# A change to a kernel

A Trainium2 kernel in raw Bass. Each change is traced through the code before it is run; then its result is given, and at the end why.

## The inputs

From the reference program:

~~~python
kernel_name = 'mk_xattn_ffn_d1_seqx_r8_a8bc39'
~~~

The reference program's inputs, by name, type and shape:

~~~text
x: float32 [8, 128, 256]
ctx_2048: float32 [8, 128, 256]
L0_xattn_Wh: float32 [2, 128, 128]
L0_xattn_wg_w: float32 [256, 256]
L0_xattn_wo_w: float32 [256, 256]
L0_xattn_gn_gamma: float32 [256]
L0_xattn_gn_beta: float32 [256]
L0_ffn_gate_w: float32 [64, 256]
L0_ffn_w_gate_up: float32 [64, 352, 256]
L0_ffn_w_down: float32 [64, 256, 176]
L0_ffn_ws_gate_up: float32 [704, 256]
L0_ffn_ws_down: float32 [256, 352]
~~~

## The kernel

This version passes the check below. Parts that the changes do not touch are left out, as marked.

~~~python
import numpy as np
import concourse.bass as bass
from concourse import mybir
from contextlib import ExitStack
B, S, D = 8, 128, 256
N = B * S
H, HD = 2, 128
KD = D // 128
E, F, TOPK = 64, 176, 6
SF = 2 * F
SC = (128, 128, SF - 256)
SW = 128 * len(SC)
LN_EPS, GN_EPS, TOP_EPS = 1e-5, 1e-3, 1e-20
MAXE = N // 128
BLK = MAXE + 1
COLS = (MAXE - 1) * E
EXTRA = (N * TOPK) // 128
TILES = E + EXTRA
ROW = 272
F1, F2 = 128, F - 128
UG = 64
GUW = 2 * F1 + UG + F2
WROW = KD * GUW + D
R = 16
U = R
GRP = 8
XR = 8
YR = 8
NACC = 4
MC = 4
MW = B * D // MC
LOOK_X, LOOK_R = XR - 1, 3
X_HELD = 2
SORTED = B - 2
NEWTON = 2
SEED = float(0x5f3759df - 2 ** 31)
ZROWS = 8
STEPS = B + 5
RETIRE = 60
LATE_ACC = (1, 2, 0)
KEPT = B - 2
P_BANK, V_BANK, SCORE = (2, 3, 6, 7), (4, 5, 0, 2), (3, 6)
X_BANK, W_BANK = (0, 1, 0, 1), (0, 3, 0, 3)
HALF = 4 * S
def program(nc, x, ctxT, Wh, wg, wo, gam, bet, gw, wa, wb, wsg, wsd, cst, out):
    f32, i32, u32 = mybir.dt.float32, mybir.dt.int32, mybir.dt.uint32
    ALU, ACT, AX = mybir.AluOpType, mybir.ActivationFunctionType, mybir.AxisListType
    xs = nc.dram_tensor("x_slots", [E * N, ROW], f32).ap()
    xm = xs[0:128 * E, :].rearrange("(r e) c -> r e c", e=E)
    acc = [out] + [nc.dram_tensor(f"acc_{j}", [N + 128, D], f32).ap() for j in range(1, NACC)]
    lst_d = nc.dram_tensor("tile_list", [128, 2], i32).ap()
    with ExitStack() as ctx:
        def sb(name, shape, dt=f32):
            return ctx.enter_context(nc.sbuf_tensor(name, shape, dt))
        def sem(name):
            return ctx.enter_context(nc.semaphore(name))
        X = sb("X", [128, B, D])
        CT = sb("CT", [128, H, N])
        XN = sb("XN", [128, B, D])
        XNT = sb("XNT", [128, KD, N])
        PT = sb("PT", [128, H, N])
        HX = sb("HX", [128, B, ROW])
        HN, HID, HE, HW = HX[:, :, 0:D], HX[:, :, D], HX[:, :, D + 1:D + 1 + TOPK], HX[:, :, D + 1 + TOPK:D + 1 + 2 * TOPK]
        VXG = sb("VXG", [128, XR * ROW])
        V = VXG[:, 0:H * B * HD].rearrange("p (h b e) -> p h b e", h=H, b=B)
        XG = VXG[:, :].rearrange("p (g c) -> p g c", g=XR)
        XO = HX
        HT = CT
        WR = XN[:, :, :].rearrange("p b d -> p (b d)").rearrange("p (k n) -> p k n", k=KD)
        KEEP = XNT[:, :, :].rearrange("p k n -> p (k n)")[:, 0:(B - KEPT) * SW].rearrange("p (b c n) -> p b c n", b=B - KEPT, c=len(SC))
        SH = sb("SH", [128, KEPT, D])
        YN = PT[:, :, :].rearrange("p h n -> p (h n)").rearrange("p (b d) -> p b d", b=B)
        WH3 = sb("WH3", [128, 3 * H * HD])
        WH, WHT, WW = (WH3[:, j * H * HD:(j + 1) * H * HD].rearrange("p (h e) -> p h e", h=H) for j in range(3))
        WGS = sb("WGS", [128, 2 * KD * D + KD * 2 * SF])
        WGT = WGS[:, 0:KD * D].rearrange("p (k d) -> p k d", k=KD)
        WOT = WGS[:, KD * D:2 * KD * D].rearrange("p (k d) -> p k d", k=KD)
        WSG = WGS[:, 2 * KD * D:].rearrange("p (k f) -> p k f", k=KD)
        GWT = sb("GWT", [128, KD, E])
        WSD = sb("WSD", [128, len(SC), D])
        GAM = sb("GAM", [128, KD])
        BET = sb("BET", [128, KD])
        CST = sb("CST", [128, 512])
        IDN, TRI, MASK = CST[:, 0:128], CST[:, 128:256], CST[:, 256:512]
        ONE = sb("ONE", [128, 128])
        IOE = sb("IOE", [128, BLK * E])
        THR = sb("THR", [128, COLS])
        RANKS = sb("RANKS", [128, BLK * E])
        SPARE = sb("SPARE", [128, 3])
        PM64 = sb("PM64", [128, 1])
        PMIN = sb("PMIN", [128, 1])
        ZERO = sb("ZERO", [128, 512])
        PID = sb("PID", [128, B], i32)
        SHARE = sb("SHARE", [128, 4, TOPK])
        WT = sb("WT", [128, 4])
        SLOT = sb("SLOT", [128, B, TOPK], i32)
        ATB = sb("ATB", [128, 3 * H * S])
        AT, AT0, AT1 = (ATB[:, j * H * S:(j + 1) * H * S].rearrange("p (h s) -> p h s", h=H) for j in range(3))
        VAL = ATB[:, 0:BLK * E]
        DMP = WH3[:, 0:BLK * E]
        NHALF = sb("NHALF", [128, 1])
# ... lines 102 to 104 left out
        STG = sb("STG", [128, B, 6])
        MVG = sb("MVG", [128, B, 2])
        VE1 = sb("VE1", [128, B])
        VEG = sb("VEG", [128, B])
        VE2 = sb("VE2", [128, 1])
        RSG = sb("RSG", [128, B])
        NBG = sb("NBG", [128, B])
# ... lines 112 to 114 left out
        NH = sb("NH", [128, 1])
        NT = sb("NT", [128, 1], i32)
        NA = sb("NA", [128, 1])
        NY = sb("NY", [128, 1])
        ZG = sb("ZG", [128, 2, KD, 128])
        ZT = sb("ZT", [128, 2, KD, 128])
        NM = sb("NM", [128, 1])
        EX = sb("EX", [128, E])
        ZS = sb("ZS", [128, 1])
        TOP = sb("TOP", [128, 8])
        IDX = sb("IDX", [128, 8], u32)
        HP = sb("HP", [128, 8])
        HS = sb("HS", [128, 2, 8])
        TS = sb("TS", [128, 1])
        TD = sb("TD", [128, 1])
        RT = sb("RT", [128, 1])
        OH = sb("OH", [128, 2, TOPK, E])
        XI = OH[:, :, :, :].rearrange("p n j e -> p (n j e)")[:, 0:BLK * E]
        SEL = sb("SEL", [128, TOPK, E])
        RK = sb("RK", [128, TOPK])
        M = sb("M", [128, 2, E])
        MS = sb("MS", [128, B + 1, E])
        WARM = sb("WARM", [128, 1])
        SEX = sb("SEX", [128, SF])
        SSG = sb("SSG", [128, SF])
        SAC = sb("SAC", [128, SF])
        SACT = sb("SACT", [128, len(SC), 128])
        OVF = sb("OVF", [128, COLS])
        PRE = sb("PRE", [128, COLS])
        LE = sb("LE", [128, COLS])
        CNT = sb("CNT", [128, 1])
        LST = sb("LST", [128, 2], i32)
        XIR = sb("XIR", [128, U], i32)
        TT = sb("TT", [1, 2], i32)
        LROW = sb("LROW", [1, 256], i32)
        IDR = sb("IDR", [128, U], i32)
        YS = YN
        XT = sb("XT", [128, 2, KD, 128])
        SG = sb("SG", [128, 2, 2, 128])
        AC = sb("AC", [128, 2, 2, 128])
        WA = sb("WA", [128, R * WROW])
        WB = sb("WB", [128, R * D])
        SUM = [X[:, :, :].rearrange("p b d -> p (b d)"), CT[:, :, :].rearrange("p h n -> p (h n)"),
               XN[:, :, :].rearrange("p b d -> p (b d)"), WGS[:, 0:B * D]]
        ZROW = WA[:, (R - 3) * WROW:(R - 3) * WROW + ZROWS * ROW]
        RANK, ZB, WO, STB, LOGIT, GATE, UP, SDB = range(8)
        PS = ctx.enter_context(nc.psum_tensor("PS", [128, 8, 512], f32))
        ld = {n: sem("ld_" + n) for n in ("ctx0", "ctx1", "wh", "x0", "x1", "idn", "cst", "wg", "wo", "gb", "gw", "wsg", "wsd")}
        s_const, s_init = sem("s_const"), sem("s_init")
        s_wt, s_wtc, s_ww, s_wwc, s_p, s_pc, s_v, s_vc, s_xn, s_xt, s_xta, s_xtd = (
            sem(n) for n in ("s_wt", "s_wtc", "s_ww", "s_wwc", "s_p", "s_pc", "s_v", "s_vc", "s_xn", "s_xt", "s_xta", "s_xtd"))
        s_sc, s_a, s_wr, s_wrc, s_o = (sem(n) for n in ("s_sc", "s_a", "s_wr", "s_wrc", "s_o"))
        s_zt, s_zg, s_z, s_wo, s_x2, s_h, s_ht, s_htc = (
            sem(n) for n in ("s_zt", "s_zg", "s_z", "s_wo", "s_x2", "s_h", "s_ht", "s_htc"))
        s_lg, s_nm, s_ex, s_m, s_rk, s_slot = (sem(n) for n in ("s_lg", "s_nm", "s_ex", "s_m", "s_rk", "s_slot"))
        s_sgu, s_sex, s_sact, s_st, s_stc, s_sd, s_shc = (
            sem(n) for n in ("s_sgu", "s_sex", "s_sact", "s_st", "s_stc", "s_sd", "s_shc"))
        s_v1, s_r1, s_vg, s_rg, s_nb, s_yn, s_v2, s_r2 = (
            sem(n) for n in ("s_v1", "s_r1", "s_vg", "s_rg", "s_nb", "s_yn", "s_v2", "s_r2"))
        s_cnt, s_list, s_lstd, s_lrow = sem("s_cnt"), sem("s_list"), sem("s_lstd"), sem("s_lrow")
        s_tsc, s_ost, s_share = sem("s_tsc"), sem("s_ost"), sem("s_share")
        s_pos = [sem(f"s_pos{p}") for p in range(TOPK)]
        s_xi, s_xinit, s_wbz = sem("s_xi"), sem("s_xinit"), sem("s_wbz")
        s_dve = sem("s_dve")
        s_w = [sem(f"s_w{u}") for u in range(GRP)]
        s_g = [sem(f"s_g{u}") for u in range(XR)]
        s_og = [sem(f"s_og{u}") for u in range(XR)]
        s_acc = [sem(f"s_acc{u}") for u in range(NACC)]
        s_id, s_xr, s_xt2, s_gate, s_gu, s_sg, s_act, s_d, s_y = (
            sem(n) for n in ("m_id", "m_xr", "m_xt", "m_gate", "m_gu", "m_sg", "m_act", "m_d", "m_y"))
        s_fin, s_turn, s_xturn, s_sp = sem("s_fin"), sem("s_turn"), sem("s_xturn"), sem("s_sp")
        s_sum0, s_sum1, s_sum2, s_sum3 = ([sem(f"s_sum{j}_{c}") for c in range(MC)] for j in range(NACC))
        s_sum = sem("s_sum")
        s_mark, s_tail = sem("s_mark"), sem("s_tail")
        block = ctx.enter_context(nc.Block())
        def late_tiles(eng, T, tile, t=E):
            with eng.If(T > t):
                tile(t // U, t % U)
                if t + 1 < TILES - 1:
                    late_tiles(eng, T, tile, t + 1)
        def sums_of(j):
            return acc[j][0:N, :].rearrange("(b p) d -> p b d", p=128)
        def piece(j, c):
            return SUM[j][:, c * MW:(c + 1) * MW]
        def piece_rows(j, c):
            return piece(j, c).rearrange("p (b d) -> p b d", d=D), sums_of(j)[:, c * B // MC:(c + 1) * B // MC, :]
        def home(t):
            return t % NACC if t < RETIRE else LATE_ACC[(t - RETIRE) % len(LATE_ACC)]
        def on_home(t):
            return t // NACC if t < RETIRE else RETIRE // NACC + (t - RETIRE) // len(LATE_ACC)
        def tile_landed(eng, i, n):
            if not isinstance(i, int):
                ge(eng, s_acc[n % NACC], i * (16 * U // NACC) + 16 * (n // NACC + 1))
            elif i * U + n >= 0:
                eng.wait_ge(s_acc[home(i * U + n)], 16 * (on_home(i * U + n) + 1))
        def scattered(eng, K, j):
            if j in LATE_ACC:
                late = (K + (E - RETIRE + len(LATE_ACC) - 1 - LATE_ACC.index(j))) * 43 // 128
                eng.wait_ge(s_acc[j], late * 16 + 16 * (RETIRE // NACC))
            else:
                eng.wait_ge(s_acc[j], 16 * (RETIRE // NACC))
        def sum_in(eng, j, c, landed):
            here, rows = piece_rows(j, c)
            eng.dma_start(here, rows).then_inc(landed[c], 16)
        def ge(eng, s, v):
            if not isinstance(v, int) or v > 0:
                eng.wait_ge(s, v)
        def rows_loaded(eng, i, w):
            if isinstance(i, int) and i * U + w >= E:
                eng.wait_ge(s_og[w % XR], i * (16 * U // XR) + (16 * (w // XR + 1) - 16 * E // XR))
            else:
                eng.wait_ge(s_g[w % XR], i * (16 * U // XR) + 16 * (w // XR + 1))
        def slot_rows(i, w):
            return (XO if isinstance(i, int) and i * U + w >= E else XG)[:, w % XR, :]
        def heads_of(b):
            return PS[:, 4 + b // 2, (b % 2) * D:(b % 2 + 1) * D]
        @block.sync
        def _(sp):
            def x_in(half):
                sp.dma_start(X[:, 4 * half:4 * half + 4, :], x[:, 4 * half:4 * half + 4, :]).then_inc(ld[f"x{half}"], 16)
            def ctx_in(half):
                cols = slice(half * HALF, (half + 1) * HALF)
                sp.dma_start(CT[:, :, cols], ctxT[:, :, cols]).then_inc(ld[f"ctx{half}"], 16)
            sp.dma_start(WH, Wh).then_inc(ld["wh"], 16)
            sp.dma_start(IDN, cst[:, 0:128]).then_inc(ld["idn"], 16)
            ctx_in(0)
            x_in(0)
# ... lines 242 to 256 left out
            def shared_out(s):
                sp.wait_ge(s_shc, s + 1)
                sp.dma_start(acc[1][s * S:(s + 1) * S, :], SH[:, s, :]).then_inc(s_ost, 16)
            def load(u, e):
                big, rest = ((wa[e], wb[e]) if isinstance(e, int) else
                             (wa[bass.ds(e, 1)].rearrange("o p n -> (o p) n"), wb[bass.ds(e, 1)].rearrange("o p n -> (o p) n")))
                sp.dma_start(WA[:, u * WROW:(u + 1) * WROW], big).then_inc(s_w[u % GRP], 16)
                sp.dma_start(WB[0:F2, u * D:(u + 1) * D], rest).then_inc(s_w[u % GRP], 16)
            def load_next(i, u, e):
                sp.wait_ge(s_d, i * U + (u - R + 1))
                sp.sem_inc(s_sp)
                sp.wait_ge(s_w[u % GRP], i * (32 * U // GRP) + 32 * (u // GRP))
                sp.sem_inc(s_sp)
                load(u, e)
            sp.wait_ge(s_wbz, 1)
            for t in range(R):
                if t == R - 3:
                    sp.wait_ge(s_xinit, 17)
                ge(sp, s_w[t % GRP], 32 * (t // GRP))
                load(t, t)
            for j in range(1, NACC):
                first = KEPT if j == 1 else 0
                sp.dma_start(acc[j][first * S:N + 128, :].rearrange("(p r) d -> p r d", p=128),
                             ZERO[:, 0:D].unsqueeze(1).to_broadcast([128, BLK - first, D])).then_inc(s_init, 16)
            for i in range(4 + KEPT):
                if i < B:
                    sp.wait_ge(s_x2, i + 1)
                    sp.dma_start(out[i * S:(i + 1) * S, :], X[:, i, :]).then_inc(s_ost, 16)
                if i >= 5:
                    shared_out(i - 5)
            def x_first(t):
                if t < TOPK:
                    sp.wait_ge(s_pos[TOPK - 1 - t], 32)
                sp.dma_start(XG[:, t, :], xm[:, t, :]).then_inc(s_g[t], 16)
            sp.wait_ge(s_tsc, 16 * TOPK * SORTED)
            for t in range(4):
                x_first(t)
            shared_out(KEPT - 1)
            sp.wait_ge(s_list, 1)
            sp.dma_start(lst_d, LST[:]).then_inc(s_lstd, 16)
            for t in range(4, XR):
                x_first(t)
            sp.wait_ge(s_lstd, 16)
            sp.dma_start(LROW[:], lst_d.rearrange("(o t) c -> o (t c)", o=1)).then_inc(s_lrow, 16)
            T = sp.value_load(TT[0:1, 0:1], min_val=E, max_val=TILES - 1)
            K = sp.value_load(TT[0:1, 1:2], min_val=0, max_val=TILES - 1 - E)
            sp.wait_ge(s_lrow, 16)
            with sp.Fori(1, E // U) as i:
                for u in range(U):
                    load_next(i, u, i * U + u)
            def load_late(i, u):
                e = sp.value_load(LROW[0:1, bass.ds(i * (2 * U) + (2 * u + 1), 1)], min_val=0, max_val=E - 1)
                load_next(i, u, e)
            load_late(E // U, 0)
            late_tiles(sp, T, lambda i, u: load_late(i + (u + 1) // U, (u + 1) % U))
            scattered(sp, K, 3)
            for c in range(MC):
                if c >= 2:
                    sp.wait_ge(s_sum3[c - 2], 16)
                sum_in(sp, 3, c, s_sum3)
            for j, landed in ((2, s_sum2), (0, s_sum0), (1, s_sum1)):
                scattered(sp, K, j)
                for c in range(MC):
                    sum_in(sp, j, c, landed)
            for c in range(MC):
                here, rows = piece_rows(0, c)
                sp.wait_ge(s_sum, c + 1)
                sp.dma_start(rows, here).then_inc(s_fin, 16)
            sp.wait_ge(s_fin, 16 * MC)
        @block.gpsimd
        def _(pool):
            nc.gpsimd.memset(ZERO[:], 0.0).then_inc(s_init, 2)
            nc.gpsimd.memset(ONE[:], 1.0)
            nc.gpsimd.memset(MS[:, 0, :], 0.0)
            nc.gpsimd.memset(NHALF[:], -0.5)
            nc.gpsimd.memset(HP[:], -1.0)
            nc.gpsimd.memset(HX[:, :, D + 1 + 2 * TOPK:ROW], 0.0)
            nc.gpsimd.iota(PID[:], [[S, B]], base=0, channel_multiplier=1)
            nc.gpsimd.iota(RANKS[:], [[128, BLK], [0, E]], base=0, channel_multiplier=1,
                           allow_small_or_imprecise_dtypes=True)
            nc.gpsimd.iota(SPARE[:, 0:1], [[0, 1]], base=N, channel_multiplier=1,
                           allow_small_or_imprecise_dtypes=True)
            nc.gpsimd.iota(SPARE[:, 1:2], [[0, 1]], base=-N, channel_multiplier=-1,
                           allow_small_or_imprecise_dtypes=True)
            nc.gpsimd.iota(SPARE[:, 2:3], [[0, 1]], base=0, channel_multiplier=E,
                           allow_small_or_imprecise_dtypes=True)
            nc.gpsimd.iota(IOE[:], [[0, BLK], [1, E]], base=0, channel_multiplier=0,
                           allow_small_or_imprecise_dtypes=True)
            nc.gpsimd.iota(THR[:], [[128, MAXE - 1], [0, E]], base=128, channel_multiplier=0,
                           allow_small_or_imprecise_dtypes=True)
            nc.gpsimd.iota(PM64[:], [[0, 1]], base=-E, channel_multiplier=1,
                           allow_small_or_imprecise_dtypes=True).then_inc(s_init, 1)
            pool.wait_ge(s_init, 3)
            nc.gpsimd.tensor_scalar(PMIN[:], PM64[:], float(E), float(E), ALU.add, ALU.min).then_inc(s_const, 1)
# ... lines 351 to 356 left out
            def group_scale(g):
                c = slice(2 * g, 2 * g + 2)
                pool.wait_ge(s_vg, g + 1)
                nc.gpsimd.tensor_tensor(RSG[:, c], VEG[:, c], minus_half[:, 0:2], ALU.pow).then_inc(s_rg, 1)
            group_scale(0)
            for i in range(B + 2):
# ... lines 363 to 365 left out
                for j in range(TOPK):
                    if j == 2 and i == 2:
                        group_scale(3)
                    if j == 2 and i < NEWTON:
                        pool.wait_ge(s_v2, i + 1)
                        ge(pool, s_h, i)
                        nc.gpsimd.tensor_tensor(RS2[:], VE2[:], NHALF[:], ALU.pow).then_inc(s_r2, 1)
                    if 0 <= k < SORTED:
                        if j == 0:
                            if k == 0:
                                pool.wait_ge(s_xinit, 17)
                            pool.wait_ge(s_slot, k + 1)
                        pool.indirect_dma_start(xs, bass.IndirectOffsetOnAxis(ap=SLOT[:, k, j:j + 1], axis=0),
                                                HX[:, k, :], None).then_inc(s_tsc, 16)
            def sorted_rows(k, p):
                pool.indirect_dma_start(xs, bass.IndirectOffsetOnAxis(ap=SLOT[:, k, p:p + 1], axis=0),
                                        HX[:, k, :], None).then_inc(s_pos[p], 16)
            pool.wait_ge(s_slot, B - 1)
# ... lines 384 to 391 left out
            def gather(i, w):
                t = i * U
                pool.wait_ge(s_xi, t + (w - E + 1))
                if t + w >= E + XR:
                    pool.wait_ge(s_act, t + (w - XR + 1))
                pool.sem_inc(s_turn)
                pool.indirect_dma_start(XO[:, w % XR, :].bitcast(i32), None, xs.bitcast(i32),
                                        bass.IndirectOffsetOnAxis(ap=XIR[:, w % U:w % U + 1], axis=0)).then_inc(s_og[w % XR], 16)
            def step(i, u):
                t = i * U
                if isinstance(i, int) and i == 0 and u == 0:
                    pool.wait_ge(s_init, 3 + NACC * 16)
                    pool.wait_ge(s_ost, 16 * (B + KEPT))
                if isinstance(i, int) and i == 0 and u == U - XR:
                    pool.wait_ge(s_tsc, 16 * TOPK * SORTED)
                    for p in range(TOPK):
                        pool.wait_ge(s_pos[p], 32)
                if isinstance(i, int) and i == 0 and u >= U - XR:
                    gather(E // U, u - (U - XR))
                pool.wait_ge(s_id, t + (u + 1))
                pool.sem_inc(s_turn)
                pool.wait_ge(s_y, t + (u + 1))
                if isinstance(i, int):
                    j = home(t + u)
                    ge(pool, s_acc[j], 16 * on_home(t + u))
                else:
                    j = u % NACC
                    ge(pool, s_acc[j], i * (16 * U // NACC) + 16 * (u // NACC))
                pool.sem_inc(s_turn)
                pool.indirect_dma_start(acc[j],
                                        bass.IndirectOffsetOnAxis(ap=IDR[:, u:u + 1], axis=0),
                                        YS[:, u % YR, :], None, compute_op=ALU.add).then_inc(s_acc[j], 16)
            for u in range(U):
# ... lines 425 to 428 left out
            for u in range(U):
                step(E // U - 1, u)
            pool.wait_ge(s_list, 1)
            T = pool.value_load(TT[0:1, 0:1], min_val=E, max_val=TILES - 1)
            def late_step(i, u):
                step(i, u)
                if i * U + u + XR < TILES + LOOK_R:
                    with pool.If(T > i * U + (u + XR - LOOK_R)):
                        gather(i, u + XR)
# ... lines 438 to 441 left out
        def _(act):
            def product(j):
                act.wait_ge(s_p, j + 1)
                nc.scalar.copy(PT[:, j % 2, (j // 2) * HALF:(j // 2 + 1) * HALF], PS[:, P_BANK[j], :]).then_inc(s_pc, 1)
            def value(g):
                act.wait_ge(s_v, g + 1)
                nc.scalar.copy(V[:, :, 2 * g:2 * g + 2, :],
                               PS[:, V_BANK[g], :].rearrange("p (h b e) -> p h b e", h=H, b=2)).then_inc(s_vc, 1)
            def relu_gate(g):
                act.wait_ge(s_wr, g + 1)
                nc.scalar.activation(WR[:, g % 2, (g // 2) * HALF:(g // 2 + 1) * HALF], PS[:, W_BANK[g], :],
                                     ACT.Relu).then_inc(s_wrc, 1)
            def normalise(b):
                act.wait_ge(s_nb, b // 2 + 1)
                nc.scalar.activation(YN[:, b, :], heads_of(b), ACT.Identity,
                                     bias=NBG[:, b:b + 1], scale=RSG[:, b:b + 1]).then_inc(s_yn, 1)
            def affine(b):
                act.wait_ge(s_zt, b + 1)
                ge(act, s_z, b - 1)
                for k in range(KD):
                    last = nc.scalar.activation(ZG[:, b % 2, k, :], PS[:, ZB, k * 128:(k + 1) * 128], ACT.Identity,
                                                bias=BET[:, k:k + 1], scale=GAM[:, k:k + 1])
                last.then_inc(s_zg, 1)
            def rows_in(t, w):
                ge(act, s_xr, t + (w + 1))
                ge(act, s_gu, t + (w - 1))
                nc.scalar.copy(XT[:, w % 2, :, :],
                               PS[:, w % 2, 0:256].rearrange("p (k n) -> p k n", k=KD)).then_inc(s_xt2, 1)
            def hidden_shared(s):
                act.wait_ge(s_st, s + 1)
                if s < KEPT:
                    ge(act, s_sd, s)
                nc.scalar.copy(SACT[:] if s < KEPT else KEEP[:, s - KEPT, :, :],
                               PS[:, STB, 0:SW].rearrange("p (c n) -> p c n", c=len(SC))).then_inc(s_stc, 1)
# ... lines 476 to 535 left out
            def x_load(w, e):
                rows = xm[:, e, :] if isinstance(e, int) else xm[:, bass.ds(e, 1), :].rearrange("r o c -> r (o c)")
                act.dma_start(XG[:, w % XR, :], rows).then_inc(s_g[w % XR], 16)
            def silu(t, w):
                act.wait_ge(s_gate, t + (w + 1))
                ge(act, s_act, t + (w - 1))
                nc.scalar.activation(SG[:, w % 2, 0, :], PS[:, 2 + w % 2, 0:128], ACT.Silu)
                nc.scalar.activation(SG[0:F2, w % 2, 1, :], PS[0:F2, 2 + w % 2, 128:256], ACT.Silu).then_inc(s_sg, 1)
            def step(i, u):
                t = i * U
                silu(t, u + 1)
                if isinstance(i, int) and t + u == X_HELD:
                    act.wait_ge(s_tsc, 16 * TOPK * SORTED)
                    for p in range(TOPK):
                        act.wait_ge(s_pos[p], 32)
                    for w in range(XR, u + LOOK_X):
                        x_next(i, w)
                w = u + LOOK_X
                if not isinstance(i, int) or X_HELD + LOOK_X <= t + w < E:
                    x_next(i, w)
                finish_step(i, u)
            def x_next(i, w):
                t = i * U
                ge(act, s_act, t + (w - XR + 1))
                act.sem_inc(s_xturn)
                x_load(w, t + w)
            def late_step(i, u):
                silu(i * U, u + 1)
                finish_step(i, u)
            def finish_step(i, u):
                t = i * U
                rows_in(t, u + LOOK_R)
                act.wait_ge(s_d, t + (u + 1))
                tile_landed(act, i, u - YR)
                act.wait_ge(s_share, t + (u + 1))
                nc.scalar.activation(YS[:, u % YR, :], PS[:, 6 + u % 2, 0:D], ACT.Copy,
                                     scale=WT[:, u % 4:u % 4 + 1]).then_inc(s_y, 1)
# ... lines 573 to 580 left out
            for u in range(U):
                step(E // U - 1, u)
            act.wait_ge(s_list, 1)
            T = act.value_load(TT[0:1, 0:1], min_val=E, max_val=TILES - 1)
            late_tiles(act, T, late_step)
        @block.vector
        def _(dve):
            count = [0]
            def tick(ins):
                count[0] += 1
                ins.then_inc(s_dve, 1)
                return count[0]
            def need(n):
                dve.wait_ge(s_dve, n)
            def link(ins):
                need(tick(ins))
            v = nc.vector
            def x_stats(half):
                c = slice(4 * half, 4 * half + 4)
                dve.wait_ge(ld[f"x{half}"], 16)
                for b in range(4 * half, 4 * half + 4):
                    n = tick(v.bn_stats(ST1[:, b, :], X[:, b, :]))
                need(n)
                for b in range(4 * half, 4 * half + 4):
                    n = tick(v.bn_aggr(MV1[:, b, :], ST1[:, b, :]))
                need(n)
                v.tensor_scalar(VE1[:, c], MV1[:, c, 1], LN_EPS, None, ALU.add).then_inc(s_v1, 1)
# ... lines 608 to 621 left out
            dve.wait_ge(s_sc, 1)
            link(v.scalar_tensor_tensor(AT0, PS[:, SCORE[0]:SCORE[1] + 1:SCORE[1] - SCORE[0], 0:S],
                                        float(np.float32(1.0) / np.sqrt(np.float32(HD))),
                                        MASK.rearrange("p (h s) -> p h s", h=H), ALU.mult, ALU.mult))
            link(v.scalar_tensor_tensor(AT1, AT0, -1.0, AT0, ALU.mult, ALU.max))
            v.tensor_scalar(AT, AT1, 1.0, None, ALU.max).then_inc(s_a, 1)
            def group_stats(g):
                c = slice(2 * g, 2 * g + 2)
                dve.wait_ge(s_o, g + 1)
                for b in (2 * g, 2 * g + 1):
                    n = tick(v.bn_stats(STG[:, b, :], heads_of(b)))
                need(n)
                for b in (2 * g, 2 * g + 1):
                    n = tick(v.bn_aggr(MVG[:, b, :], STG[:, b, :]))
                need(n)
                v.tensor_scalar(VEG[:, c], MVG[:, c, 1], GN_EPS, None, ALU.add).then_inc(s_vg, 1)
            def group_bias(g):
                c = slice(2 * g, 2 * g + 2)
                dve.wait_ge(s_rg, g + 1)
                v.scalar_tensor_tensor(NBG[:, c], MVG[:, c, 0], -1.0, RSG[:, c], ALU.mult, ALU.mult).then_inc(s_nb, 1)
            def h_rows(b):
                if b < NEWTON:
                    dve.wait_ge(s_r2, b + 1)
                v.tensor_scalar(HN[:, b, :], X[:, b, :], MV2[:, 0:1], (RS2 if b < NEWTON else NY)[:, 0:1],
                                ALU.subtract, ALU.mult).then_inc(s_h, 1)
            def seed_shift():
                return tick(v.tensor_scalar(NT[:], NH[:].bitcast(i32), 1, None, ALU.logical_shift_right))
            def seed():
                return tick(v.tensor_scalar(NY[:].bitcast(i32), NT[:], -1.0, SEED, ALU.mult, ALU.add))
            def square():
                return tick(v.scalar_tensor_tensor(NA[:], NY[:], VE2[:, 0:1], NY[:], ALU.mult, ALU.mult))
            def refine():
                return tick(v.scalar_tensor_tensor(NY[:], NA[:], -1.5, NY[:], ALU.add, ALU.mult))
            def mark_rows():
                dve.wait_ge(s_cnt, 1)
                over = tick(v.tensor_tensor(OVF[:].rearrange("p (k e) -> p k e", e=E),
                                            PS[:, LOGIT, 0:E].unsqueeze(1).to_broadcast([128, MAXE - 1, E]),
                                            THR[:].rearrange("p (k e) -> p k e", e=E), ALU.is_gt))
                v.tensor_tensor(VAL.rearrange("p (k e) -> p k e", e=E),
                                PS[:, LOGIT, 0:E].unsqueeze(1).to_broadcast([128, BLK, E]),
                                RANKS[:].rearrange("p (k e) -> p k e", e=E), ALU.is_gt).then_inc(s_mark, 1)
                need(over)
                upto = tick(v.tensor_tensor_scan(PRE[:], OVF[:], ZERO[:, 0:COLS], 0.0, ALU.add, ALU.add))
                dve.wait_ge(s_mark, 1)
                v.tensor_scalar(DMP, VAL, SPARE[:, 1:2], SPARE[:, 0:1], ALU.mult, ALU.add)
                return upto
            def list_tiles(upto):
                need(upto)
                link(v.tensor_scalar(LE[:], PRE[:], PM64[:, 0:1], 0.0, ALU.is_le, ALU.add, accum_out=CNT[:, 0:1]))
                link(v.tensor_tensor(CNT[:], CNT[:], PMIN[:], ALU.add))
                link(v.tensor_copy(LST[:, 0:1], CNT[:]))
                v.tensor_scalar(TT[:, 0:1], PRE[0:1, COLS - 1:COLS], float(E), None, ALU.add)
                v.tensor_copy(TT[:, 1:2], PRE[0:1, COLS - 1:COLS])
                v.tensor_scalar(LST[:, 1:2], LST[:, 0:1], E - 1, None, ALU.bitwise_and).then_inc(s_list, 1)
            def overflow_rows(part):
                if part == 0:
                    n = tick(v.scalar_tensor_tensor(XI.rearrange("p (k e) -> p k e", e=E),
                                                    RANKS[:].rearrange("p (k e) -> p k e", e=E), float(E),
                                                    IOE[:, 0:E].unsqueeze(1).to_broadcast([128, BLK, E]), ALU.mult, ALU.add))
                elif part == 1:
                    n = tick(v.scalar_tensor_tensor(XI, XI, SPARE[:, 2:3], VAL, ALU.subtract, ALU.mult))
                else:
                    n = tick(v.tensor_scalar(XI, XI, SPARE[:, 2:3], None, ALU.add))
                return n
            group_stats(0)
            group_bias(0)
            dve.wait_ge(s_const, 1)
            v.tensor_copy(HID.bitcast(i32), PID[:])
            for i in range(STEPS):
                b, r, k, s = (j if 0 <= j < B else None for j in (i, i - 1, i - 2, i - 3))
                if i in (2, 3):
                    group_bias(i)
                if b is not None:
                    dve.wait_ge(s_zg, b + 1)
                    dve.wait_ge(s_wrc, 2 * (b // 4) + 2)
                    ge(dve, s_wo, b - 1)
                    v.tensor_tensor(ZT[:, b % 2, :, :], ZG[:, b % 2, :, :], WR[:, :, b * S:(b + 1) * S],
                                    ALU.mult).then_inc(s_z, 1)
                if k is not None:
                    dve.wait_ge(s_rk, k + 1)
                    sel = tick(v.tensor_tensor(SEL[:], OH[:, k % 2, :, :],
                                               PS[:, RANK, 0:E].unsqueeze(1).to_broadcast([128, TOPK, E]), ALU.mult))
                    need(sel)
                    link(v.tensor_reduce(RK[:], SEL[:], AX.X, ALU.add))
                    v.scalar_tensor_tensor(SLOT[:, k, :], RK[:], float(E),
                                           HE[:, k, :] if k < SORTED else HS[:, k % 2, 0:TOPK],
# ... lines 708 to 710 left out
                if r is not None:
                    dve.wait_ge(s_lg, r + 1)
                    v.tensor_reduce(NM[:], PS[:, LOGIT, 0:E], AX.X, ALU.max, negate=True).then_inc(s_nm, 1)
                if b is not None:
                    dve.wait_ge(s_wo, b + 1)
# ... lines 716 to 729 left out
                if r is not None:
# ... lines 731 to 735 left out
                    td = tick(v.scalar_tensor_tensor(TD[:], ZS[:], TOP_EPS, TS[:], ALU.mult, ALU.add))
                newton = b is not None and b >= NEWTON
                if newton:
                    need(mv)
# ... lines 740 to 744 left out
                if r is not None:
# ... lines 746 to 750 left out
                    if r >= SORTED:
                        chosen = HS[:, r % 2, 0:TOPK]
                        link(v.max(HS[:, r % 2, :], HP[:]))
                    oh = tick(v.tensor_tensor(OH[:, r % 2, :, :], IOE[:, 0:E].unsqueeze(1).to_broadcast([128, TOPK, E]),
                                              chosen.unsqueeze(2).to_broadcast([128, TOPK, E]), ALU.is_equal))
# ... lines 756 to 782 left out
                if i == 0:
                    group_bias(1)
                if b is not None and b < NEWTON:
                    h_rows(b)
                if s is not None:
# ... lines 788 to 796 left out
            def rows_to(t, w, col, src):
                c = slice(col, col + 1) if isinstance(col, int) else bass.ds(col, 1)
                v.scalar_tensor_tensor(IDR[:, w % U:w % U + 1], src[:, D:D + 1].bitcast(i32), VAL[:, c], DMP[:, c],
                                       ALU.mult, ALU.add).then_inc(s_id, 1)
                ge(dve, s_y, t + (w - 3))
                v.scalar_tensor_tensor(SHARE[:, w % 4, :], src[:, D + 1:D + 1 + TOPK], IOE[:, c],
                                       src[:, D + 1 + TOPK:D + 1 + 2 * TOPK], ALU.is_equal, ALU.mult,
                                       accum_out=WT[:, w % 4:w % 4 + 1]).then_inc(s_share, 1)
            def hidden(t, w):
                dve.wait_ge(s_sg, t + (w + 1))
                dve.wait_ge(s_gu, t + (w + 1))
                ge(dve, s_d, t + (w - 1))
                v.tensor_tensor(AC[:, w % 2, 0, :], SG[:, w % 2, 0, :], PS[:, 4 + w % 2, 0:128], ALU.mult)
                v.tensor_tensor(AC[0:F2, w % 2, 1, :], SG[0:F2, w % 2, 1, :], PS[UG:UG + F2, 2 + w % 2, 128:256],
                                ALU.mult).then_inc(s_act, 1)
            def overflow_index(i, w):
                col = dve.value_load(LROW[0:1, bass.ds(i * (2 * U) + 2 * w, 1)], min_val=0, max_val=BLK * E - 1)
                v.tensor_copy(XIR[:, w % U:w % U + 1], XI[:, bass.ds(col, 1)]).then_inc(s_xi, 1)
            def step(i, u):
                t = i * U
                w = u + 1
                if isinstance(i, int) and i * U + w >= E:
                    col = dve.value_load(LROW[0:1, bass.ds(i * (2 * U) + 2 * w, 1)], min_val=0, max_val=BLK * E - 1)
                else:
                    col = t + w
                rows_loaded(dve, i, w)
                tile_landed(dve, i, w - U)
                src = slot_rows(i, w)
                rows_to(t, w, col, src)
                hidden(t, w)
                if isinstance(i, int) and i >= E // U:
                    overflow_index(i, u + XR)
            dve.wait_ge(s_g[0], 16)
            rows_to(0, 0, 0, XG[:, 0, :])
            hidden(0, 0)
            for u in range(U):
                step(0, u)
                if u in (2, 4, 6):
                    need(overflow_rows((u - 2) // 2))
                if u == U - XR - 1:
                    dve.wait_ge(s_lrow, 16)
                if u >= U - XR - 1 and u < U - 1:
                    overflow_index(0, E + u - (U - XR - 1))
            with dve.Fori(1, E // U - 1) as i:
                for u in range(U):
                    step(i, u)
            for u in range(U - 1):
                step(E // U - 1, u)
            dve.wait_ge(s_list, 1)
            T = dve.value_load(TT[0:1, 0:1], min_val=E, max_val=TILES - 1)
            step(E // U - 1, U - 1)
            late_tiles(dve, T, step)
            def total(j, k, c):
                return v.tensor_tensor(piece(j, c), piece(j, c), piece(k, c), ALU.add)
            for c in range(MC):
                dve.wait_ge(s_sum3[c], 16)
                dve.wait_ge(s_sum2[c], 16)
                n = tick(total(2, 3, c))
            need(n)
            dve.wait_ge(s_tail, B - KEPT)
            need(tick(v.tensor_tensor(piece(2, MC - 1), piece(2, MC - 1), PS[:, 0, 0:MW], ALU.add)))
            for c in range(MC):
                dve.wait_ge(s_sum0[c], 16)
                n = tick(total(0, 2, c))
            need(n)
            for c in range(MC):
                dve.wait_ge(s_sum1[c], 16)
                total(0, 1, c).then_inc(s_sum, 1)
        @block.tensor
        def _(pe):
            mm, tr = nc.tensor.matmul, nc.tensor.transpose
            def x_rows(g):
                pe.wait_ge(s_xn, 2 * g + 2)
                if g >= 2:
                    pe.wait_ge(s_xta, g - 1)
                for k in range(KD):
                    for b in range(2):
                        last = tr(PS[:, X_BANK[g], (k * 2 + b) * 128:(k * 2 + b + 1) * 128],
                                  XN[:, 2 * g + b, k * 128:(k + 1) * 128], IDN)
                last.then_inc(s_xt, 1)
            def warm(n):
                mm(PS[:, 7, 0:n], ZERO[:, 0:128], ZERO[:, 0:n], start=True, stop=True)
            def product(j):
                mm(PS[:, P_BANK[j], :], WW[:, j % 2, :], CT[:, j % 2, (j // 2) * HALF:(j // 2 + 1) * HALF],
                   start=True, stop=True).then_inc(s_p, 1)
            def value(g):
                for h in range(H):
                    for b in range(2):
                        last = mm(PS[:, V_BANK[g], (h * 2 + b) * 128:(h * 2 + b + 1) * 128],
                                  CT[:, h, (2 * g + b) * S:(2 * g + b + 1) * S], WH[:, h, :], start=True, stop=True)
                last.then_inc(s_v, 1)
            def scores(half):
                for h in range(H):
                    for b in range(4 * half, 4 * half + 4):
                        last = mm(PS[:, SCORE[h], 0:S], PT[:, h, b * S:(b + 1) * S],
                                  XNT[:, h, b * S:(b + 1) * S], start=(b == 0), stop=(b == B - 1))
                return last
            def gate(g):
                if g >= 2:
                    pe.wait_ge(s_wrc, g - 1)
                for k in range(KD):
                    last = mm(PS[:, W_BANK[g], :], WGT[:, k, (g % 2) * 128:(g % 2 + 1) * 128],
                              XNT[:, k, (g // 2) * HALF:(g // 2 + 1) * HALF], start=(k == 0), stop=(k == KD - 1))
                last.then_inc(s_wr, 1)
            def attend(g):
                for h in range(H):
                    last = mm(PS[:, 4 + g, :].rearrange("p (b h e) -> p b h e", b=2, h=H)[:, :, h, :], AT[:, h, :],
                              V[:, h, 2 * g:2 * g + 2, :], start=True, stop=True)
                last.then_inc(s_o, 1)
            def z_rows(b):
                pe.wait_ge(s_yn, b + 1)
                ge(pe, s_zg, b)
                for k in range(KD):
                    last = tr(PS[:, ZB, k * 128:(k + 1) * 128], YN[:, b, k * 128:(k + 1) * 128], IDN)
                last.then_inc(s_zt, 1)
            def rows(i, w):
                t = i * U
                rows_loaded(pe, i, w)
                ge(pe, s_xt2, t + (w - 1))
                for k in range(KD):
                    last = tr(PS[:, w % 2, k * 128:(k + 1) * 128], slot_rows(i, w)[:, k * 128:(k + 1) * 128], IDN)
                last.then_inc(s_xr, 1)
            def turn_shared(s):
                pe.wait_ge(s_sact, s + 1)
                ge(pe, s_stc, s)
                if s == 0:
                    pe.wait_ge(s_wrc, 4)
                for c, n in enumerate(SC):
                    last = tr(PS[0:n, STB, c * 128:(c + 1) * 128], SAC[:, c * 128:c * 128 + n], IDN)
                last.then_inc(s_st, 1)
            pe.wait_ge(s_init, 2)
            warm(512)
            pe.wait_ge(ld["wh"], 16)
            pe.wait_ge(ld["idn"], 16)
            for h in range(H):
                last = tr(PS[:, 0, h * 128:(h + 1) * 128], WH[:, h, :], IDN)
            last.then_inc(s_wt, 1)
            warm(128)
            pe.wait_ge(s_wtc, 1)
            for h in range(H):
                last = mm(PS[:, 1, h * 128:(h + 1) * 128], WHT[:, h, :], WHT[:, h, :], start=True, stop=True)
            last.then_inc(s_ww, 1)
            pe.wait_ge(ld["ctx0"], 16)
            value(0)
            pe.wait_ge(s_wwc, 1)
            product(0)
            product(1)
            value(1)
            pe.wait_ge(ld["ctx1"], 16)
# ... lines 946 to 969 left out
            for i in range(STEPS):
                if 0 <= i - 2 < B:
# ... lines 972 to 977 left out
                    ge(pe, s_slot, k)
                    mm(PS[:, RANK, 0:E], TRI, M[:, k % 2, :], start=True, stop=False)
                    mm(PS[:, RANK, 0:E], ONE[:], MS[:, k, :], start=False, stop=True).then_inc(s_rk, 1)
                    if k == B - 1:
                        mm(PS[:, LOGIT, 0:E], ONE[:], MS[:, B, :], start=True, stop=True).then_inc(s_cnt, 1)
                if 0 <= i - 1 < B:
                    r = i - 1
# ... lines 985 to 988 left out
                    for k in range(KD):
                        last = tr(PS[:, LOGIT, 256 + k * 128:256 + (k + 1) * 128], HN[:, r, k * 128:(k + 1) * 128], IDN)
                    last.then_inc(s_ht, 1)
                if 0 <= i - 4 < B - 1:
                    turn_shared(i - 4)
                if i < B:
                    pe.wait_ge(s_z, i + 1)
                    ge(pe, s_x2, i)
                    for k in range(KD):
                        last = mm(PS[:, WO, 0:D], ZT[:, i % 2, k, :], WOT[:, k, :], start=(k == 0), stop=(k == KD - 1))
                    last.then_inc(s_wo, 1)
                if 0 <= i - 1 < B:
# ... lines 1001 to 1004 left out
                    for k in range(KD):
                        last = mm(PS[:, LOGIT, 0:E], HT[:, k, r * S:(r + 1) * S], GWT[:, k, :],
                                  start=(k == 0), stop=(k == KD - 1))
                    last.then_inc(s_lg, 1)
# ... lines 1009 to 1015 left out
                if 0 <= i - 3 < B:
# ... lines 1017 to 1021 left out
                    for g in range(2):
                        for k in range(KD):
                            last = mm(PS[:, GATE + g, 0:SF], HT[:, k, s * S:(s + 1) * S], WSG[:, k, g * SF:(g + 1) * SF],
                                      start=(k == 0), stop=(k == KD - 1))
                    last.then_inc(s_sgu, 1)
                if 0 <= i - 4 < KEPT:
# ... lines 1028 to 1033 left out
                    for c, n in enumerate(SC):
                        last = mm(PS[:, SDB, 0:D], SACT[0:n, c, :], WSD[0:n, c, :], start=(c == 0), stop=(c == len(SC) - 1))
                    last.then_inc(s_sd, 1)
            def gate_up(i, w):
# ... lines 1038 to 1041 left out
                for c, (at, n) in enumerate(((0, F1), (F1, UG + F2), (F1 + UG + F2, F1))):
                    for k in range(KD):
                        base = w % R * WROW + k * GUW + at
                        last = mm(PS[0:n, (4 if c == 2 else 2) + w % 2, c % 2 * 128:(c % 2 + 1) * 128], WA[:, base:base + n], XT[:, w % 2, k, :],
                                  start=(k == 0), stop=(k == KD - 1))
                    if c == 1:
                        last.then_inc(s_gate, 1)
                last.then_inc(s_gu, 1)
            def step(i, u):
                t = i * U
                gate_up(i, u + 1)
                rows(i, u + LOOK_R)
                pe.wait_ge(s_act, t + (u + 1))
                ge(pe, s_y, t + (u - 1))
                mm(PS[:, 6 + u % 2, 0:D], AC[:, u % 2, 0, :], WA[:, u * WROW + KD * GUW:(u + 1) * WROW], start=True, stop=False)
                mm(PS[:, 6 + u % 2, 0:D], AC[:, u % 2, 1, :], WB[:, u * D:(u + 1) * D],
                   start=False, stop=True).then_inc(s_d, 1)
            rows(0, 0)
            rows(0, 1)
# ... lines 1061 to 1065 left out
            for u in range(U):
                step(0, u)
            pe.wait_ge(s_list, 1)
            T = pe.value_load(TT[0:1, 0:1], min_val=E, max_val=TILES - 1)
            with pe.Fori(1, E // U - 1) as i:
# ... lines 1071 to 1076 left out
            for m in range(B - KEPT):
                for c, n in enumerate(SC):
                    last = mm(PS[:, 0, m * D:(m + 1) * D], KEEP[0:n, m, c, :], WSD[0:n, c, :],
                              start=(c == 0), stop=(c == len(SC) - 1))
                last.then_inc(s_tail, 1)
def shape_constants():
    f = np.float32
    gam = (1.0 - 2.0 ** (-5.0 - np.arange(H, dtype=f))).astype(f)
    idx = np.arange(S, dtype=f)
    expo = idx[None, :] - idx[:, None]
    d = np.where(expo[None] <= 0, gam[:, None, None] ** expo[None], f(0)).astype(f)
    d = (d / np.sqrt(d.sum(axis=-1, dtype=f))[:, None, :]).astype(f)
    mask_t = d.transpose(2, 0, 1).reshape(S, H * S)
    tri = np.triu(np.ones((128, 128), f), 1)
    return np.ascontiguousarray(np.concatenate([np.eye(128, dtype=f), tri, mask_t], axis=1), dtype=f)
def kernel(**inputs):
# ... lines 1093 to 1118 left out
    args = [nc.dram_tensor("in_" + k, v.shape, f32, kind="ExternalInput").ap() for k, v in arrays.items()]
    out = nc.dram_tensor("out_rows", (N + 128, D), f32, kind="ExternalOutput").ap()
# ... lines 1121 to 1124 left out
~~~

## The check

Each version is built for the chip and then run in the instruction-level simulator with its race detector on. The run must end, and the outputs must be finite and agree with the reference within bounds. A version can fail by a data race, a semaphore race, a deadlock, NaN or inf, wrong values, a read of memory that it has not written, or a refusal by the build. The simulator fills memory that was never written with NaN and refuses most reads of bytes that still belong to an earlier tile.

## Change 1, to the kernel above

~~~diff
--- before.py
+++ after.py
@@ -31,6 +31,7 @@
 MW = B * D // MC
 LOOK_X, LOOK_R = XR - 1, 3
 X_HELD = 2
+LIST_W = 6
 SORTED = B - 2
 NEWTON = 2
 SEED = float(0x5f3759df - 2 ** 31)
@@ -48,7 +49,6 @@
     xs = nc.dram_tensor("x_slots", [E * N, ROW], f32).ap()
     xm = xs[0:128 * E, :].rearrange("(r e) c -> r e c", e=E)
     acc = [out] + [nc.dram_tensor(f"acc_{j}", [N + 128, D], f32).ap() for j in range(1, NACC)]
-    lst_d = nc.dram_tensor("tile_list", [128, 2], i32).ap()
     with ExitStack() as ctx:
         def sb(name, shape, dt=f32):
             return ctx.enter_context(nc.sbuf_tensor(name, shape, dt))
@@ -144,6 +144,7 @@
         LE = sb("LE", [128, COLS])
         CNT = sb("CNT", [128, 1])
         LST = sb("LST", [128, 2], i32)
+        LSF = sb("LSF", [128, 2])
         XIR = sb("XIR", [128, U], i32)
         TT = sb("TT", [1, 2], i32)
         LROW = sb("LROW", [1, 256], i32)
@@ -171,7 +172,7 @@
             sem(n) for n in ("s_sgu", "s_sex", "s_sact", "s_st", "s_stc", "s_sd", "s_shc"))
         s_v1, s_r1, s_vg, s_rg, s_nb, s_yn, s_v2, s_r2 = (
             sem(n) for n in ("s_v1", "s_r1", "s_vg", "s_rg", "s_nb", "s_yn", "s_v2", "s_r2"))
-        s_cnt, s_list, s_lstd, s_lrow = sem("s_cnt"), sem("s_list"), sem("s_lstd"), sem("s_lrow")
+        s_cnt, s_list, s_lturn, s_lrow = sem("s_cnt"), sem("s_list"), sem("s_lturn"), sem("s_lrow")
         s_tsc, s_ost, s_share = sem("s_tsc"), sem("s_ost"), sem("s_share")
         s_pos = [sem(f"s_pos{p}") for p in range(TOPK)]
         s_xi, s_xinit, s_wbz = sem("s_xi"), sem("s_xinit"), sem("s_wbz")
@@ -292,21 +293,18 @@
             for t in range(4):
                 x_first(t)
             shared_out(KEPT - 1)
-            sp.wait_ge(s_list, 1)
-            sp.dma_start(lst_d, LST[:]).then_inc(s_lstd, 16)
             for t in range(4, XR):
                 x_first(t)
-            sp.wait_ge(s_lstd, 16)
-            sp.dma_start(LROW[:], lst_d.rearrange("(o t) c -> o (t c)", o=1)).then_inc(s_lrow, 16)
+            sp.wait_ge(s_list, 1)
             T = sp.value_load(TT[0:1, 0:1], min_val=E, max_val=TILES - 1)
             K = sp.value_load(TT[0:1, 1:2], min_val=0, max_val=TILES - 1 - E)
-            sp.wait_ge(s_lrow, 16)
             with sp.Fori(1, E // U) as i:
                 for u in range(U):
                     load_next(i, u, i * U + u)
             def load_late(i, u):
                 e = sp.value_load(LROW[0:1, bass.ds(i * (2 * U) + (2 * u + 1), 1)], min_val=0, max_val=E - 1)
                 load_next(i, u, e)
+            sp.wait_ge(s_lrow, 1)
             load_late(E // U, 0)
             late_tiles(sp, T, lambda i, u: load_late(i + (u + 1) // U, (u + 1) % U))
             scattered(sp, K, 3)
@@ -672,7 +670,12 @@
                 link(v.tensor_copy(LST[:, 0:1], CNT[:]))
                 v.tensor_scalar(TT[:, 0:1], PRE[0:1, COLS - 1:COLS], float(E), None, ALU.add)
                 v.tensor_copy(TT[:, 1:2], PRE[0:1, COLS - 1:COLS])
-                v.tensor_scalar(LST[:, 1:2], LST[:, 0:1], E - 1, None, ALU.bitwise_and).then_inc(s_list, 1)
+                link(v.tensor_scalar(LST[:, 1:2], LST[:, 0:1], E - 1, None, ALU.bitwise_and))
+                v.tensor_copy(LSF[:], LST[:]).then_inc(s_list, 1)
+            def list_row():
+                dve.wait_ge(s_lturn, 1)
+                v.tensor_copy(LROW[:].rearrange("o (t c) -> o c t", c=2),
+                              PS[0:1, LIST_W % 2, 256:512].rearrange("o (c t) -> o c t", c=2)).then_inc(s_lrow, 1)
             def overflow_rows(part):
                 if part == 0:
                     n = tick(v.scalar_tensor_tensor(XI.rearrange("p (k e) -> p k e", e=E),
@@ -833,8 +836,10 @@
                 step(0, u)
                 if u in (2, 4, 6):
                     need(overflow_rows((u - 2) // 2))
+                if u == LIST_W:
+                    list_row()
                 if u == U - XR - 1:
-                    dve.wait_ge(s_lrow, 16)
+                    dve.wait_ge(s_lrow, 1)
                 if u >= U - XR - 1 and u < U - 1:
                     overflow_index(0, E + u - (U - XR - 1))
             with dve.Fori(1, E // U - 1) as i:
@@ -913,6 +918,13 @@
                 t = i * U
                 rows_loaded(pe, i, w)
                 ge(pe, s_xt2, t + (w - 1))
+                if isinstance(i, int) and t + w == LIST_W:
+                    pe.wait_ge(s_list, 1)
+                    for c in range(2):
+                        last = mm(PS[0:1, w % 2, 256 + c * 128:256 + (c + 1) * 128], LSF[:, c:c + 1], IDN, start=True, stop=True)
+                    last.then_inc(s_lturn, 1)
+                if isinstance(i, int) and t + w == LIST_W + 2:
+                    pe.wait_ge(s_lrow, 1)
                 for k in range(KD):
                     last = tr(PS[:, w % 2, k * 128:(k + 1) * 128], slot_rows(i, w)[:, k * 128:(k + 1) * 128], IDN)
                 last.then_inc(s_xr, 1)
~~~

### Trace

1. The hunks in order.
 - `LIST_W = 6` is a new constant.
 - The DRAM buffer `lst_d` goes.
 - `LSF`, [128, 2] f32 in SBUF, is new, at 8 bytes per partition.
 - Semaphore `s_lstd` is replaced by `s_lturn`.
 - SP loses its two list DMAs and the waits on `s_lstd` and `s_lrow`. `wait_ge(s_list, 1)` moves after the `x_first` loop, and `wait_ge(s_lrow, 1)` moves before the first `load_late`.
 - DVE `list_tiles` links the `bitwise_and`, then copies `LST` to `LSF` and increments `s_list`.
 - DVE `list_row` is new: it waits `s_lturn`, copies PSUM bank 0, columns 256:512 of partition 0, to `LROW`, and increments `s_lrow` by 1.
 - The DVE loop calls `list_row()` after `step(0, 6)`; its wait on `s_lrow` drops from 16 to 1.
 - PE `rows` gains, at w = 6, a wait on `s_list` and two matmuls; at w = 8 it gains a wait on `s_lrow`.

2. Does any printed line still use the removed names? The printed uses of `lst_d` and `s_lstd` were the declarations and the SP lines, all removed in the diff. `LSF` is written whole by `v.tensor_copy(LSF[:], LST[:])` before `s_list` reaches 1, and PE waits on `s_list` before reading it. `LST` column 0 is covered by the earlier `link`, and column 1 by the new `link`. Those bytes are written and ordered.

3. Are the new operands legal? The matmul has stationary `LSF[:, c:c + 1]`, 128 by 1, and moving `IDN`, 128 by 128, so the output is [1, 128] fp32 at partition 0. Columns 256:384 and 384:512 stay inside one 2 KiB bank. Each matmul is its own group with start and stop, so clearing written-bits destroys no open sum. The largest column number is below BLK*E = 17*64 = 1088, small for fp32. DVE has one PSUM input and writes SBUF. The order in `LROW` is also right: the rearranged destination puts c = 0 at even entries and c = 1 at odd entries, as `load_late` and `overflow_index` read them. Layout closes.

4. SP: are the tile count and list read in time? `T` and `K` come from `TT` after `s_list`. The two `TT` writes sit before the final DVE increment on the same queue, with linked instructions behind them; the removed list DMAs carried no other order for them. `LROW` is first read by SP inside `load_late(E // U, 0)`, after `wait_ge(s_lrow, 1)`. That is ordered, provided `s_lrow` is ever incremented.

5. Who increments `s_lrow`? Only `list_row`. It is called in the DVE loop `for u in range(U)`, where the body begins with `step(0, u)` and only afterwards reaches `if u == LIST_W: list_row()`. So DVE must complete the waits of `step(0, 6)` first. That step takes `w = u + 1` = 7 and calls `hidden(0, 7)`, which has `dve.wait_ge(s_sg, t + (w + 1))` and `dve.wait_ge(s_gu, t + (w + 1))`: both demand 8.

6. PE order by hand. `step(0, u)` issues `gate_up(i, u + 1)`, then `rows(i, u + LOOK_R)`, with LOOK_R = 3, then the down product.
 - u = 0: `gate_up` 1, `rows` 3.
 - u = 3: `gate_up` 4, `rows` 6. Here PE waits `s_list` and issues the two matmuls, and `s_lturn` becomes 1.
 - u = 4: `gate_up` 5, `rows` 7.
 - u = 5: `gate_up` 6, `rows` 8. Here `t + w == LIST_W + 2`, so `pe.wait_ge(s_lrow, 1)` holds PE.
 - u = 6: `gate_up` 7, `rows` 9.
 `gate_up` 7 is therefore issued only after the wait inside `rows(0, 8)`.

7. Can `s_gu` reach 8 before that wait? Each `gate_up` ends with `last.then_inc(s_gu, 1)`. Up to the wait, the loop has issued `gate_up` 1 to 6, giving 6. Lines before the loop are left out; `hidden(0, 0)` needs `s_gu` at 1, so one `gate_up(0, 0)` belongs there, giving 7. The indexing of `gate_up(i, u + 1)` and of the `s_gu` waits leaves no room for an eighth. `s_sg` is no way round: `silu(t, 7)` waits `s_gate` at 8, which also comes from `gate_up` 7.

8. The cycle is then closed. PE in `rows(0, 8)` waits for `s_lrow`. DVE would raise it in `list_row`, but stands in `hidden(0, 7)` for `s_gu` at 8. That count needs `gate_up(0, 7)`, which is behind the PE wait. Could another engine release it? SP and ACT only wait on these; ACT has no increment of `s_lrow` or `s_gu`. Does the DVE queue let `list_row` pass? The Trainium skill's tensor engine page gives VectorE a strict FIFO, and a wait on its sequencer stops later instructions; the PE reordering concerns only weight loads. Timing of the input data does not enter.

9. A second place: after `s_lturn`, `rows(0, 6)` goes on to transpose into bank 0, columns 0:256, with nothing holding it for DVE's read of columns 256:512 of the same bank. The Trainium skill's PSUM page counts different columns of one bank and quadrant as a collision. Is it reached? DVE's read lies in `list_row`, which step 8 shows is never arrived at, while PE and ACT work of `rows` 6 can finish. So this hazard does not occur ahead of the stop.

10. The wait at `u == U - XR - 1`, which is u = 7, also stands behind `list_row` in DVE order and adds nothing. The removed DMAs leave the `x_first` loads intact: tiles 4 to 7 now load without waiting for the list, so `rows` 6 gets its `s_g` on its own.

11. Weighing: the circular wait among PE, DVE and `s_lrow` is certain on every schedule and is met in the first pass of the expert loop, at tile 7. The bank overlap in step 9 lies beyond it and stays unreached. The forecast is that the run stops with instructions waiting for ever.

Verdict before the run: it deadlocks (chance of passing: 3 in 100).

### Result

The version deadlocked.

~~~text
DeadlockException: Deadlock detected!
simulate(): machine quiescent with 9 timeline(s) still parked — deadlock:
  Core 0: PE waits for DVE, DVE waits for ACT, ACT waits for PE.
  The program has branches, so an instruction said to be still to come may never run.
  Core 0: PE is stuck at I-9208 (Matmult, kernel.py:929): s_lrow (Sem164) is 0 and must be >= 1. DVE I-5841 (TensorCopy, kernel.py:677) would add 1, but comes 5 instructions after I-5835, where DVE is stuck.
  Core 0: DVE is stuck at I-5835 (EventSemaphore, just before kernel.py:812): m_sg (Sem211) is 7 and must be >= 8. ACT I-3778 (Activation, kernel.py:541) would add 1, but comes 6 instructions after I-3770, where ACT is stuck; 88 more instructions would add to it.
  Core 0: ACT is stuck at I-3770 (EventSemaphore, just before kernel.py:466): m_xr (Sem207) is 8 and must be >= 9. PE I-9209 (Matmult, kernel.py:929) would add 1, but comes 1 instruction after I-9208, where PE is stuck; 89 more instructions would add to it.
  Core 0: SP is stuck at I-277 (EventSemaphore, just before kernel.py:264): m_d (Sem213) is 5 and must be >= 6. PE I-9213 (Matmult, kernel.py:1069) would add 1, but comes 4 instructions after I-9208, where PE is stuck; 89 more instructions would add to it.
  Core 0: PL is stuck at I-2059 (EventSemaphore, just before kernel.py:419): m_y (Sem214) is 5 and must be >= 6. ACT I-3774 (Activation, kernel.py:569) would add 1, but comes 3 instructions after I-3770, where ACT is stuck; 89 more instructions would add to it.
~~~

## Trying a fix

Step 8 found this cycle: PE at line 929 needs `s_lrow` at 1, found 0, while DVE still owes `m_sg` 8 (found 7). The message routes it through ACT, parked in `rows_in(0, 8)` on `m_xr` 9, found 8. Step 9's bank overlap is mended too.

~~~diff
--- before.py
+++ after.py
@@ -837,5 +837,5 @@
                 if u in (2, 4, 6):
                     need(overflow_rows((u - 2) // 2))
-                if u == LIST_W:
+                if u == LIST_W - LOOK_R:
                     list_row()
                 if u == U - XR - 1:
@@ -924,5 +924,4 @@
                         last = mm(PS[0:1, w % 2, 256 + c * 128:256 + (c + 1) * 128], LSF[:, c:c + 1], IDN, start=True, stop=True)
                     last.then_inc(s_lturn, 1)
-                if isinstance(i, int) and t + w == LIST_W + 2:
                     pe.wait_ge(s_lrow, 1)
                 for k in range(KD):
~~~

`list_row` now follows DVE `step(0, 3)`, whose `hidden(0, 4)` needs only `gate_up` 4, issued before `rows(0, 6)`. ACT reaches `silu(0, 4)` after `rows_in(0, 5)`, also served earlier. PE now waits for the list copy before transposing into bank 0, so neither PE nor ACT overlaps DVE's read. Counts and space stay unchanged. The remaining risk is a hidden wait in left-out lines or a fault in the list copy's first execution; a pass is likely. Chance of passing: 88 in 100.

The patched version passed the check.

The pass confirms that the circle is gone; the patched version was not run on a chip. "DVE still owes `m_sg` 8" is false: DVE waits and ACT's `silu` increments. "Step 9's bank overlap" did not exist before the patch; the earlier call makes the moved wait needed. "Needs only `gate_up` 4" omits `s_d` at 3, which PE also raises ahead of `rows(0, 6)`, in its steps 0 to 2.

## Why change 1 failed

A wait needs an increment reachable without passing it; this follows from the code and the message. Before the change nothing in PE's printed lines waited for `LROW`, and PE's printed wait on `s_list` came after its first pass: SP's DMA filled `LROW`, and DVE waited for it at `u == U - XR - 1`. A chip would likely hang too: the Trainium skill's hang page names unsatisfiable semaphore waits as a cause, though no chip run is shown.

The trace in hindsight. The forecast was right. Steps 5 and 6 decided it.

Step 8 is false in "stands in `hidden(0, 7)` for `s_gu` at 8": DVE stands at the earlier `s_sg` wait. The reported circle goes through ACT; the `s_gu` circle lies behind it.

Step 7 leaned on left-out lines for the first `gate_up`; the seven tiles counted in `m_sg` agree with it.

Step 9 is false in treating the transposes of `rows(0, 6)` and DVE's read as unordered, and step 11 repeats it. In DVE's order `list_row` stands behind the `s_sg` wait of `hidden(0, 7)`. ACT reaches that `silu` only after `rows_in` of tile 6, which waits `s_xr` for those transposes and copies bank 0 out. The patched version reads earlier, behind `hidden(0, 4)`, where this order is lost; its wait ahead of the transposes supplies another.

Step 3 is false in "17*64 = 1088": `MAXE` is 1024/128 = 8, so `BLK` is 9 and the bound is 576. The conclusion stands.

To carry over. When a wait is added to one engine's software pipeline for a step placed in another engine's loop, compare which tile each engine has reached: whatever the second engine needs from the first before that step, directly or through a third engine, must be issued ahead of the new wait.
